# A change to a kernel

A Trainium2 kernel in raw Bass. Each change is traced through the code before it is run; then its result is given, and at the end why.

## The inputs

From the reference program:

~~~python
kernel_name = 'mk_flamingo_gated_d4_seqx_r4_6a131f'
~~~

The reference program's inputs, by name, type and shape:

~~~text
x: float32 [16, 256, 256]
ctx_1024: float32 [16, 256, 256]
mask_BxS2_bk1: bool [16, 256]
g_xattn: float32 [4]
g_ffn: float32 [4]
L0_xattn_Wq: float32 [256, 256]
L0_xattn_Wk: float32 [256, 256]
L0_xattn_Wv: float32 [256, 256]
L0_xattn_Wo: float32 [256, 256]
L0_xattn_lambda_q1: float32 [8]
L0_xattn_lambda_k1: float32 [8]
L0_xattn_lambda_q2: float32 [8]
L0_xattn_lambda_k2: float32 [8]
L0_xattn_subln_w: float32 [16]
L0_ffn_cn_w1: float32 [256, 256]
L0_ffn_cn_b1: float32 [256]
L0_ffn_cn_w2: float32 [256, 128]
L0_ffn_cn_b2: float32 [128]
L0_ffn_cn_w3: float32 [128, 64]
L0_ffn_cn_b3: float32 [64]
L0_ffn_cn_w4: float32 [64, 1]
L0_ffn_cn_b4: float32 [1]
L0_ffn_gc_w1: float32 [256, 128]
L0_ffn_gc_b1: float32 [128]
L0_ffn_gc_w2: float32 [128, 64]
L0_ffn_gc_b2: float32 [64]
L0_ffn_gc_w3: float32 [64, 1]
L0_ffn_gc_b3: float32 [1]
L0_ffn_adaptive_range: float32 [1]
L1_xattn_Wq: float32 [256, 512]
L1_xattn_Wkv: float32 [256, 1024]
L1_xattn_Wo: float32 [512, 256]
L1_xattn_ln_x_g: float32 [256]
L1_xattn_ln_x_b: float32 [256]
L1_xattn_ln_l_g: float32 [256]
L1_xattn_ln_l_b: float32 [256]
L1_xattn_ln_o_g: float32 [256]
L1_xattn_ln_o_b: float32 [256]
L1_ffn_router_w: float32 [256, 8]
L1_ffn_router_b: float32 [8]
L1_ffn_routed_w1: float32 [8, 256, 128]
L1_ffn_routed_w3: float32 [8, 256, 128]
L1_ffn_routed_w2: float32 [8, 128, 256]
L1_ffn_shared_w1: float32 [2, 256, 128]
L1_ffn_shared_w3: float32 [2, 256, 128]
L1_ffn_shared_w2: float32 [2, 128, 256]
L2_xattn_Wq: float32 [256, 256]
L2_xattn_bq: float32 [256]
L2_xattn_Wk: float32 [256, 256]
L2_xattn_bk: float32 [256]
L2_xattn_Wv: float32 [256, 256]
L2_xattn_bv: float32 [256]
L2_xattn_Wo: float32 [256, 256]
L2_xattn_bo: float32 [256]
L2_ffn_q_w: float32 [256, 256]
L2_ffn_q_b: float32 [256]
L2_ffn_k_w: float32 [256, 128]
L2_ffn_k_b: float32 [128]
L2_ffn_v_w: float32 [256, 128]
L2_ffn_v_b: float32 [128]
L2_ffn_o_w: float32 [256, 256]
L2_ffn_o_b: float32 [256]
L2_ffn_router_w: float32 [256, 8]
L2_ffn_router_b: float32 [8]
L2_ffn_w1: float32 [8, 256, 512]
L2_ffn_b1: float32 [8, 512]
L2_ffn_w2: float32 [8, 512, 256]
L2_ffn_b2: float32 [8, 256]
L3_xattn_Wq: float32 [256, 256]
L3_xattn_bq: float32 [256]
L3_xattn_Wk: float32 [256, 256]
L3_xattn_bk: float32 [256]
L3_xattn_Wv: float32 [256, 256]
L3_xattn_bv: float32 [256]
L3_ffn_w1: float32 [1024, 256]
L3_ffn_b1: float32 [1024]
L3_ffn_w2: float32 [256, 1024]
L3_ffn_b2: float32 [256]
~~~

## The kernel

This version passes the check below. Parts that the changes do not touch are left out, as marked.

~~~python
from contextlib import ExitStack
import numpy as np
import concourse.bass as bass
from concourse import mybir
P = 128
BATCH, T, D = 16, 256, 256
SLOTS = 2
PASSES = BATCH // SLOTS
ELEMENTS = SLOTS * PASSES
TT = T // P
FC = D // P
EPS = 1e-5
# ... lines 13 to 34 left out
RESIDENT = [
    ("l0_wq", 512), ("l0_wk", 512), ("l0_wv", 512), ("l0_wo", 512),
    ("ident", 128), ("ones8", 1), ("ones16", 1), ("g_x", 4), ("g_f", 4), ("lam", 32), ("subln", 16),
    ("cn_w1", 512), ("cn_w2", 256), ("cn_w3", 64), ("cn_w4", 1), ("gc_w1", 256), ("gc_w2", 64), ("gc_w3", 1),
# ... lines 39 to 84 left out
SIGNALS = {
    "s_ctxT": ("ctxT",), "s_xt": ("l0.ln", "f0.ln", "l1.cln", "l1.ln", "f1.ln", "l2.ln", "f2.ln", "l3.ln", "f3.ln"), "s_ms": ("l0.norm",),
    "s_xb": ("l2.bias",), "s_vinit": ("l0.init", "l1.init", "l2.init", "f2.init", "l3.init"),
    "s_xnT": ("l0.xT", "f0.xT", "f1.xT", "l2.xT", "f2.xT", "l3.xT", "f3.xT"),
# ... lines 89 to 95 left out
    "s_gm": ("f0.mean",), "s_gw": ("f0.g3",), "s_g": ("f0.g1", "f0.g2", "f0.g3"), "s_hid": ("f0.h1", "f0.h2", "f0.h3"),
    "s_tht": ("f0.t",), "s_cur": ("f0.turn",), "s_cT": ("f0.cT",),
    "s_kvT": ("l1.cT", "l1.xT"), "s_qhi": ("l1.q",), "s_k1hi": ("l1.kc", "l1.kl"), "s_qz": ("l1.q",), "s_k1": ("l1.kc", "l1.kl"), "s_v1": ("l1.vc", "l1.vl"),
    "s_lg": ("f1.lg", "f2.lg"), "s_top": ("f1.lg", "f2.lg"), "s_act": ("f1.gate", "f2.gate"), "s_silu": ("f1.up",),
    "s_up1": ("f1.mul",), "s_uph": ("f2.up",), "s_whi": ("f2.split",), "s_wlo": ("f2.split",), "s_gelu2h": ("f2.up",), "s_gelu2": ("f2.up",), "s_up2": ("f2.part",), "s_xs": ("f2.xs",), "s_gt": ("f2.gate",), "s_cTr": ("f2.cTr",), "s_mla": ("f2.mla",),
    "s_qk3": ("l3.k", "l3.q"), "s_v3": ("l3.v",), "s_hq": ("f3.h",), "s_xfin": ("f3.out",),
}
READ = {
# ... lines 104 to 107 left out
    **{n: "s_aT" for n in SIGNALS["s_aT"]}, **{n.replace(".sum", ".down"): "s_xadd" for n in SIGNALS["s_xadd"]}, "f0.g1": "s_g", "f0.g2": "s_g", "f0.g3": "s_g",
    "f0.h1": "s_hid", "f0.h2": "s_hid", "f0.h3": "s_hid", "f0.t": "s_tht", "f0.cT": "s_cT", "l1.cT": "s_kvT", "l1.xT": "s_kvT",
# ... lines 110 to 129 left out
    for step in values(plan, s):
# ... lines 131 to 134 left out
def experts(n, s, count):
    return [(f"{n}.{what}", s, e) for e in range(count) for what in ("up", "mul" if n == "f1" else "part", "down", "sum")]
def slot_steps(s):
    cycles = [(f"f0.{n}", s, c) for c in (1, 2) for n in ("cT", "h1", "h2", "h3", "t", "turn")]
    return (
        steps_of(s, "l0.ln", "l0.xT", "l0.q", "l0.qs:0", "l0.qs:1") + scores(L0, s) + values(L0, s)
        + steps_of(s, "l1.init", "l0.norm", "l0.oT", "l0.out", "f0.ln", "f0.xT", "f0.mean", "f0.h1:0", "f0.g1", "f0.h2:0", "f0.g2",
                   "f0.h3:0", "f0.g3", "f0.t:0", "f0.turn:0") + cycles
        + steps_of(s, "f0.add", "l1.ln", "l1.xT", "l1.q", "l1.kl", "l1.vl") + probabilities(L1, s)
# ... lines 144 to 147 left out
        + steps_of(s, "l3.init", "f2.oT", "f2.mla", "f2.xs", "f2.lg", "f2.gate", "f2.cTr", "f2.b2") + experts("f2", s, MOE2)
# ... lines 149 to 159 left out
ASIDE = (("pv", "back"), ("mean", "g1", "g2", "g3", "sum"), ("init",), ("down",), ("mul", "part"))
FIRST = ("l0.ln", "l0.xT", "l0.q", "l0.qs", "l0.max", "l0.peak", "l0.shift")
def lists_of(s):
    def aside(step):
        if step[0] in FIRST:
# ... lines 165 to 167 left out
        kinds = [n for n, whats in enumerate(ASIDE) if step[0].split(".")[-1] in whats and step[0] != "l3.pv"]
# ... lines 169 to 225 left out
def numbered(steps):
    return {step: n + 1 for n, step in enumerate(steps)}
# ... lines 228 to 235 left out
EXP_RING = {step: (ring, n) for ring, steps in enumerate(EXP_STEPS) for n, step in enumerate(steps)}
# ... lines 237 to 243 left out
    stage, what = step.split(".") if "." in step else (step, "")
    return 2 if step in WIDE_STEPS or what in WIDE and stage != "l3" else 1
def placed_in_banks():
    at, place, held = 0, {}, [None] * WBANKS
    for step in UNIT_STEPS:
        n = width(step[0])
        if at + n > WBANKS:
            at = 0
        place[step] = at, n, list(dict.fromkeys(x for x in held[at:at + n] if x))
        held[at:at + n] = [step] * n
        at = (at + n) % WBANKS
    return place
BANKS = placed_in_banks()
BEFORE = {"l1": L0, "l2": L1, "f2": L2, "l3": F2}
def build(nc, x_in, ctx_in, mask_in, resident_in, stage_in, moe1_in, moe2_in, out):
    with ExitStack() as ctx:
        def sb(name, shape, dt=F32):
            return ctx.enter_context(nc.sbuf_tensor(name, shape, dt))
        def sem(name):
            return ctx.enter_context(nc.semaphore(name))
        res = sb("res", [P, RESIDENT_COLS])
        at, W_ = 0, {}
        for name, n in RESIDENT[:-len(LATE + LAST)]:
            W_[name] = res[:, at:at + n]
            at += n
        def mat(name, k):
            return W_[name].rearrange("p (k n) -> p k n", k=k)
        sel8q, sel8k, sel16q, sel16k = (sb(n, [P, 2, P], F32R) for n in ("sel8q", "sel8k", "sel16q", "sel16k"))
        w2q = sb("w2q", [P, 8, D], FP8)
        tg = sb("tg", [P, 8])
# ... lines 274 to 279 stand in the diff
        stream = sb("stream", [P, STREAM_COLS])
        stream_lo = over("stream_lo", [P, STREAM_COLS])
        W_["f3_w1"] = stream[:, 0:2048]
        late, at = {}, 0
        for name, n in LATE:
            W_[name] = stream[:, at:at + n]
            late[name] = (at, at + n)
            at += n
        pt = sb("pt", [P, EXPS, 1024])
        mp = sb("mp", [P, TT, 1024])
        tmp = sb("tmp", [P, 512])
        stats = sb("stats", [P, TT, 6])
        mv = sb("mv", [P, TT, 2])
        ve = sb("ve", [P, 32])
        rs = sb("rs", [P, 32])
        nt = sb("nt", [P, 32])
        rc = sb("rc", [P, 32])
        hib = sb("hib", [P, TT, 32], BF16)
        def per_slot(name, shape, dt=F32):
            return [sb(f"{name}{s}", shape, dt) for s in range(SLOTS)] * PASSES
        def shared(name, shape, dt, name2, shape2, dt2=F32):
            first, second = [], []
            for s in range(SLOTS):
                first.append(sb(f"{name}{s}", shape, dt))
# ... lines 304 to 308 left out
        mrows = sb("mrows", [64, T], U8)
        mrow = [mrows[32 * s:32 * s + 1, :] for s in range(SLOTS)] * PASSES
        maskb = per_slot("maskb", [P, T], BF16)
        ctxT = per_slot("ctxT", [P, FC, T])
        xnT, q_xn = shared("xnT", [P, FC, T], F32, "q_xn", [P, 2, T], F32R)
        xt, q_xt = shared("xt", [P, TT, D], F32, "q_xt", [P, 2, T], F32R)
# ... lines 315 to 318 left out
        for s in range(SLOTS):
            k1.append(sb(f"k1{s}", [P, L1_HEADS, L1_KEYS], F32R))
# ... lines 321 to 327 left out
        for s in range(SLOTS):
            va.append(sb(f"va{s}", [P, KT * L1_HEADS * (L1_DIM + 1)]))
            va_hi.append(nc.alloc_sbuf_tensor_at(f"va_hi{s}", [P, MOE2_COLS], F32R, offset=nc.sbuf_base - KT * L1_HEADS * (L1_DIM + 1) * 4))
        va = va * PASSES
        ob, ob_hi, oth, oth_lo = [], [], [], []
        for s in range(SLOTS):
            ob.append(sb(f"ob{s}", [P, 1024]))
            ob_hi.append(over(f"ob_hi{s}", [P, 4, T]))
            oth.append(sb(f"oth{s}", [P, 4, T]))
            oth_lo.append(over(f"oth_lo{s}", [P, 4, T]))
        ob, ob_hi, oth, oth_lo = (b * PASSES for b in (ob, ob_hi, oth, oth_lo))
# ... lines 339 to 341 left out
        x0T = [pt[:, s, 512:1024].rearrange("p (c t) -> p c t", c=FC) for s in range(SLOTS)] * PASSES
# ... lines 343 to 349 left out
        b2q, b2h = W_["f3_b2"], tmp[:, 0:D // 2].bitcast(F16)
# ... lines 351 to 362 left out
        s_setup_act = sem("s_setup_act")
        s_out = sem("s_out")
        S = {n: sem(n) for n in (*COUNT, "s_l1w", "s_f3w", "s_wfull", "s_dve", "s_pool", "s_x0", "s_x1", "s_cx0", "s_cx1", "s_xs0", "s_xs1",
                                 *(f"s_moe1_{n}" for n in range(RING1)), *(f"s_moe2_{n}" for n in range(RING2)))}
        s_x, s_cx, s_xs = ([S[f"{n}{s}"] for s in range(SLOTS)] * PASSES for n in ("s_x", "s_cx", "s_xs"))
        def after(name, step, s, u=0):
            return S[name], COUNT[name][step, s, u]
        def bank_of(step, s, u=0):
            at, n, _ = BANKS[step, s, u]
            return wbanks[:, 512 * at:512 * (at + n)]
        def full(eng, step, s, u=0):
            eng.wait_ge(S["s_wfull"], UNIT[step, s, u])
            return bank_of(step, s, u)
        def exp_buffer(step, s, u):
            ring, n = EXP_RING[step, s, u]
            if ring == 0:
                return pt[:, n % EXPS, :]
            if n % SPREAD_EXPS < EXPS:
                return pt_spread[s][:, n % SPREAD_EXPS, :]
            return (lent_turned if n % SPREAD_EXPS == EXPS else lent_odd)[s][:, :]
        def by_heads(plan, s):
            return va[s][:, 0:1024].rearrange("p (k h d) -> p k h d", k=TT, h=16)
        def by_heads1(s):
# ... lines 386 to 391 stand in the diff
            frm = w[:, :].rearrange("p (b c t) -> p c b t", b=2, c=2)[:, 0:c]
            return to, frm
        def q_low(s, h):
            return (qodd[s][:, h // 2, :] if h % 2 else q_even[s][h // 4][:, h // 2 % 2, :])
        def expert1(e):
            w = stream[:, e % RING1 * MOE1_COLS:(e % RING1 + 1) * MOE1_COLS]
            return (w[:, 0:256].rearrange("p (k n) -> p k n", k=FC), w[:, 256:512].rearrange("p (k n) -> p k n", k=FC),
                    w[:, 512:768].rearrange("p (k n) -> p k n", k=1))
        def expert2(e):
            cols = slice(e % RING2 * MOE2_COLS, (e % RING2 + 1) * MOE2_COLS)
            return va_hi[e % RING2][:, :], stream_lo[:, cols]
        def raw2(e):
            return raw[e % 2][:, :]
        def first_and_second(w):
            return w[:, 0:1024].rearrange("p (k n) -> p k n", k=FC), w[:, 1024:2048].rearrange("p (k n) -> p k n", k=4)
        block = ctx.enter_context(nc.Block())
        def before(s):
            return s - SLOTS
        def pair(s):
            return s - s % SLOTS, s - s % SLOTS + 1
        def pass_of(s):
            return s // SLOTS
        @block.tensor
        def _(pe):
# ... lines 416 to 429 left out
            def transpose_features(w, src, n_chunks=FC):
                return transpose_tokens(w, n_chunks, lambda tt, c: src[:, tt, c * P:(c + 1) * P])
            def transpose_probabilities(w, src, key_tiles):
                for kt in range(key_tiles):
                    for tt in range(TT):
                        mm = pe.transpose(w[:, kt * T + tt * P:kt * T + tt * P + P], src[:, tt, kt * P:(kt + 1) * P], ident)
                return mm
            def by_features(w, weight, act, m0, ms, col0=0):
                for j in range(ms):
                    for k in range(FC):
                        mm = pe.matmul(w[:, col0 + j * T:col0 + j * T + T],
                                       weight[:, k, (m0 + j) * P:(m0 + j + 1) * P], act[:, k, :],
                                       start=(k == 0), stop=(k == FC - 1))
# ... lines 443 to 450 left out
            def spread_attention(plan, what, s, u):
                st = plan.name
                if what in ("k", "q"):
# ... lines 454 to 458 left out
                    weight = mat({"l0": "l0_w", "l2": "l2_w", "f2": "f2_"}[st] + what, FC)
                    filled(by_features(take(st + "." + what, s), weight, act, 0, plan.chunks // 4))
                elif what == "v":
                    act, name = (xnT[s], "f2_v") if plan is F2 else (ctxT[s], st + "_wv")
                    filled(by_tokens(take(st + ".v", s), act, mat(name, FC), P if plan is F2 else D, FC))
                elif what in ("ks", "qs"):
# ... lines 465 to 469 left out
                    for c in range(plan.shifts):
                        for part in range(2):
                            for r in (2 * v, 2 * v + 1):
                                o = 512 * (r % 2) + c * T
                                mm = pe.matmul(w[:, o:o + T], sel[32 * r:32 * r + 32, part, :],
                                               hl[s][32 * r:32 * r + 32, part, c * T:(c + 1) * T],
                                               start=(part == 0), stop=(part == 1))
                    filled(mm)
                elif what == "max":
                    new = (after("s_qsp", st + ".qs", s, 1), after("s_ksp", st + ".ks", s, 1)) if u == 0 else ()
                    w = take(st + ".max", s, u, *new)
# ... lines 481 to 499 left out
            def attention1(what, s, u):
                if what in ("cT", "xT"):
                    w = take("l1." + what, s, 0, after("s_xt", "l1.cln" if what == "cT" else "l1.ln", s))
                    pe.wait_ge(S["s_l1w"], 16 * (pass_of(s) + 1))
                    filled(transpose_features(w, qz[s][:, 0:2, :] if what == "cT" else xt[s]))
                elif what == "q":
                    pe.wait_ge(*after("s_kvT", "l1.xT", s))
                    filled(by_features(take("l1.q", s), mat("l1_wq", FC), kvT[s][:, :, T:2 * T], 0, 4))
                elif what in ("kc", "kl"):
                    o = 0 if what == "kc" else T
                    pe.wait_ge(*after("s_kvT", "l1.cT" if what == "kc" else "l1.xT", s))
                    filled(by_features(take("l1." + what, s), mat("l1_wkv", FC), kvT[s][:, :, o:o + T], 0, 4))
                elif what in ("vc", "vl"):
                    w = take("l1." + what, s)
                    wv = mat("l1_wkv", FC)[:, :, 512:1024]
                    o = 0 if what == "vc" else T
                    filled(by_tokens(w, kvT[s][:, :, o:o + T], wv, 512, FC))
                elif what == "max":
# ... lines 518 to 523 left out
                    for tt in range(TT):
                        for n, q in enumerate((qsp[s][:, u, :], q_low(s, u))):
# ... lines 526 to 566 left out
            def project_out(plan, what, s):
                st = plan.name
                chunks = {"l0": 2, "l1": 4, "l2": 2, "f2": 1}[st]
                if what == "oT":
                    w = take(st + ".oT", s, 0, after("s_o", "l0.norm", s) if plan is L0 else after("s_back", st + ".back", s, plan.backs - 1))
                    filled(transpose_features(w, tokens(ob[s], chunks), chunks))
                else:
                    w = take(st + "." + what, s, 0, after("s_aT", st + ".oT", s))
                    a = kvT[s][:, :, :].rearrange("p a b -> p (a b)").rearrange("p (c t) -> p c t", t=T)
                    filled(by_tokens(w, a, mat(st + "_wo", chunks), D, chunks))
            def ffn_0(what, s, c):
                need = {"g1": ("s_gm", "f0.mean", s), "g2": ("s_g", "f0.g1", s), "g3": ("s_gw", "f0.g3", s),
                        "cT": ("s_cur", "f0.turn", s, c - 1), "h1": ("s_cT", "f0.cT", s, c) if c else ("s_xnT", "f0.xT", s),
                        "h2": ("s_hid", "f0.h1", s, c), "h3": ("s_hid", "f0.h2", s, c), "t": ("s_hid", "f0.h3", s, c)}[what]
                w = take("f0." + what, s, c, after(*need))
                if what == "g1":
                    for k in range(FC):
                        mm = pe.matmul(w[:, 0:1], mat("gc_w1", FC)[:, k, :], gsm[s][:, k:k + 1],
                                       start=(k == 0), stop=(k == FC - 1))
# ... lines 586 to 589 left out
                elif what == "cT":
                    mm = transpose_features(w, tokens(ob[s]) if c == 1 else xt[s])
                elif what == "h1":
                    mm = by_features(w, mat("cn_w1", FC), xnT[s], 0, 2)
                elif what == "h2":
                    mm = by_features(w, mat("cn_w2", FC), oth[s], 0, 1)
# ... lines 596 to 602 left out
            def ffn_1(what, s, e):
                w1, w3, w2 = expert1(e)
                w = take("f1." + what, s, e, *([after("s_xnT", "f1.xT", s)] if what == "lg" else [after("s_up1", "f1.mul", s, e)] if what == "down" else []))
                if what == "lg":
                    filled(by_tokens(w, xnT[s], mat("r1_w", FC), 8, FC))
# ... lines 608 to 613 left out
            def ffn_2(what, s, e):
                need = {"mla": ("s_aT", "f2.oT", s), "lg": ("s_mla", "f2.mla", s), "cTr": ("s_gt", "f2.gate", s),
                        "b2": ("s_cTr", "f2.cTr", s), "down": ("s_up2", "f2.part", s, e), "up": ("s_xs", "f2.xs", s)}[what]
                w = take("f2." + what, s, e, *([after(*need)] if what != "up" or e == 0 else []))
                if what == "mla":
                    for j in range(FC):
                        mm = pe.matmul(w[:, j * T:(j + 1) * T], W_["f2_o"][:, j * P:(j + 1) * P], kvT[s][:, 0, 0:T],
                                       start=True, stop=True)
                elif what == "lg":
                    mm = by_tokens(w, xnT[s], mat("r2_w", FC), 8, FC)
# ... lines 624 to 630 left out
                elif what == "up":
# ... lines 632 to 637 left out
                    for j in range(4):
                        parts = [(wt, a, k) for wt, a in ((hi, xhi), (lo, xhi), (hi, xlo)) for k in range(FC)]
                        for n, (wt, a, k) in enumerate(parts):
# ... lines 641 to 644 left out
                else:
                    hi, lo = (first_and_second(p)[1] for p in expert2(e))
                    for tt in range(TT):
                        parts = [(a, wt, k) for a, wt in ((ob_hi[s], hi), (oth_lo[s], hi), (ob_hi[s], lo)) for k in range(4)]
                        for n, (a, wt, k) in enumerate(parts):
# ... lines 650 to 652 left out
            def layer_3(what, s):
# ... lines 654 to 656 left out
                if what == "k":
                    mm = by_features(w, mat("l3_wk", FC), ctxT[s], 0, 2)
                elif what == "v":
                    mm = by_tokens(w, ctxT[s], mat("l3_wv", FC), D, FC)
                elif what == "q":
                    mm = by_features(w, mat("l3_wq", FC), xnT[s], 0, 2)
                elif what == "max":
                    mm = by_tokens(w, qk3[s][:, 0:2, :], qk3[s][:, 2:4, :], T, FC)
# ... lines 665 to 669 left out
            def ffn_3(what, s, c):
                w = take("f3." + what, s, c, after("s_xnT", "f3.xT", s) if what == "h" else after("s_hq", "f3.h", s, 1))
                if what == "h":
                    pe.wait_ge(S["s_f3w"], 16 * (pass_of(s) + 1))
                    filled(by_features(w, mat("f3_w1", FC), xnT[s], 4 * c, 4))
                else:
                    hq = ob[s][:, 0:512].bitcast(FP8).rearrange("p (m t) -> p m t", m=8)
# ... lines 677 to 679 left out
            for step, s, u in SCHEDULE:
# ... lines 681 to 690 left out
                elif what == "xT" and stage != "l1":
                    w = take(step, s, 0, after("s_xt", stage + ".ln", s))
                    filled(transpose_features(w, x0[s] if stage == "l0" else xt[s]))
# ... lines 694 to 705 left out
                elif stage == "f0":
# ... lines 707 to 714 left out
        def _(act):
# ... lines 716 to 718 left out
            def chunks_of(w, n=FC):
                return w[:, 0:n * T].rearrange("p (c t) -> p c t", c=n)
            def biased(dst, w, bias, n, func=ACT.Identity, **more):
                for c in range(n):
                    h = act.activation(dst[:, c, :], w[:, c * T:(c + 1) * T], func, bias=bias[:, c:c + 1], **more)
                return h
            def spread_attention(plan, what, s, u):
# ... lines 726 to 741 left out
                elif what == "qs":
# ... lines 743 to 745 left out
                    to, frm = spread_views(plan, qsp[s], w, u ^ (s % 2))
                    evac(to, frm, "s_qsp")
# ... lines 748 to 751 left out
                elif what == "ks":
# ... lines 753 to 757 left out
                    to, frm = spread_views(plan, ksp[s], w, u ^ (s % 2))
                    act.activation(to, frm, ACT.Identity, bias=W_["ones8" if plan.rows == 32 else "ones16"])\
# ... lines 760 to 785 left out
            for step, s, u in SCHEDULE:
                stage, what = step.split(".") if "." in step else (step, "")
                if (step, s, u) == FIRST_LATE:
                    act.wait_ge(s_res, 16)
                    for j, (name, a) in enumerate((("g_x", 0), ("g_f", 4))):
                        act.activation(tg[:, a:a + 4], W_[name], ACT.Tanh).then_inc(s_setup_act, 1)
# ... lines 792 to 816 left out
                elif step == "f0.g1":
                    w = full(act, step, s)
                    act.activation(gsm[s][:, 2:3], w[:, 0:1], ACT.Gelu, bias=W_["gc_b1"]).then_inc(S["s_g"], 1)
                elif step == "f0.g2":
                    w = full(act, step, s)
                    act.activation(gsm[s][0:64, 3:4], w[0:64, 0:1], ACT.Gelu, bias=W_["gc_b2"][0:64, :]).then_inc(S["s_g"], 1)
                elif step == "f0.g3":
                    act.wait_ge(*after("s_g", "f0.g2", s))
# ... lines 825 to 827 left out
                elif step == "f0.cT":
                    evac(xnT[s][:, :, :], chunks_of(full(act, step, s, u)), "s_cT")
                elif step == "f0.h1":
                    biased(oth[s], full(act, step, s, u), W_["cn_b1"], 2, ACT.Gelu).then_inc(S["s_hid"], 1)
                elif step == "f0.h2":
                    biased(oth[s][:, 2:3, :], full(act, step, s, u), W_["cn_b2"], 1, ACT.Gelu).then_inc(S["s_hid"], 1)
                elif step == "f0.h3":
                    w = full(act, step, s, u)
                    act.activation(oth[s][0:64, 3, :], w[0:64, 0:T], ACT.Gelu, bias=W_["cn_b3"][0:64, :]).then_inc(S["s_hid"], 1)
                elif step == "f0.t":
# ... lines 838 to 840 left out
                elif step in ("l1.cT", "l1.xT"):
# ... lines 842 to 845 left out
                    for c in range(FC):
# ... lines 847 to 886 left out
                elif step == "f2.mla":
                    biased(xnT[s], full(act, step, s), W_["f2_ob"], FC).then_inc(S["s_mla"], 1)
# ... lines 889 to 902 left out
                elif step in ("l3.q", "l3.k"):
# ... lines 904 to 907 left out
                    biased(qk3[s][:, o:o + 2, :], w, W_["l3_b" + what], FC).then_inc(S["s_qk3"], 1)
# ... lines 909 to 929 left out
                elif step == "f3.h":
                    hq = ob[s][:, 0:512].bitcast(FP8).rearrange("p (m t) -> p m t", m=8)
# ... lines 932 to 934 left out
        def _(dve):
            chain = [0]
            def link(ins):
                chain[0] += 1
                ins.then_inc(S["s_dve"], 1)
                dve.wait_ge(S["s_dve"], chain[0])
            def signal(ins, name, step, s, u=0):
                ins.then_inc(S[name], 1)
                dve.wait_ge(*after(name, step, s, u))
            def stats_of(src, to):
                for tt in range(TT):
                    h = dve.bn_stats(stats[:, tt, :], src(tt))
                link(h)
                for tt in range(TT):
                    h = dve.bn_aggr(to[:, tt, :], stats[:, tt, :])
                return h
            def rsqrt(v, y):
                t = nt[:, 0:v.shape[-1]]
                link(dve.tensor_scalar(y.bitcast(I32), v.bitcast(I32), -0.5, RSQRT_MAGIC, ALU.mult, ALU.add))
                for _ in range(3):
                    link(dve.scalar_tensor_tensor(t, y, -0.5, y, ALU.mult, ALU.mult))
                    link(dve.tensor_tensor(t, t, v, ALU.mult))
                    link(dve.scalar_tensor_tensor(y, t, 1.5, y, ALU.add, ALU.mult))
            def rsqrt_pair(v, half, y):
                t = nt[:, 0:TT]
                link(dve.tensor_scalar(y.bitcast(I32), v.bitcast(I32), -0.5, RSQRT_MAGIC, ALU.mult, ALU.add))
                for _ in range(3):
                    for tt in range(TT):
# ... lines 963 to 969 stand in the diff
                link(dve.tensor_scalar(half, mv[:, :, 1], EPS, -0.5, ALU.add, ALU.mult))
                rsqrt_pair(v, half, r)
                if twice:
                    once = rc[:, 0:TT]
                    link(dve.tensor_copy(once, r))
                    link(dve.tensor_tensor(v, once, once, ALU.mult))
                    link(dve.tensor_tensor(v, v, mv[:, :, 1], ALU.mult))
                    link(dve.tensor_scalar(v, v, EPS, None, ALU.add))
                    link(dve.tensor_scalar(half, v, -0.5, None, ALU.mult))
# ... lines 979 to 985 stand in the diff
                for tt in range(TT):
                    h = dve.scalar_tensor_tensor(x[s][:, tt, :], w[:, tt * stride:tt * stride + D], gate_ap(tt), x[s][:, tt, :],
                                                 ALU.mult, ALU.add)
                signal(h, "s_xadd", step, s, u)
            def spread_attention(plan, what, s, u):
                st = plan.name
                if what in ("k", "q"):
                    n = plan.chunks // 4
                    w = bank_of(st + "." + what, s)
                    dve.wait_ge(*after("s_hi", st + "." + what, s))
                    for c in range(n):
                        lo, hi, t = hl[s][:, 1, c * T:(c + 1) * T], hl[s][:, 0, c * T:(c + 1) * T].bitcast(F32), w[:, c * T:(c + 1) * T]
                        if plan is L0:
                            h = dve.tensor_tensor(lo, t, hi, ALU.subtract)
                        else:
                            b = W_[("l2_b" + what) if plan is L2 else ("f2_" + what + "b")]
                            h = dve.scalar_tensor_tensor(lo, t, b[:, c:c + 1], hi, ALU.add, ALU.subtract)
                    h.then_inc(S["s_lo"], 1)
                elif what == "v":
                    w = full(dve, st + ".v", s)
                    dve.wait_ge(*after("s_vinit", st + ".init", s))
                    dd = 8 if plan is F2 else 16
                    for kt in range(TT):
                        src = w[:, kt * 16 * dd:(kt + 1) * 16 * dd].rearrange("p (h d) -> p h d", d=dd)
                        dst = by_heads(plan, s)[:, kt, :, 0:dd]
                        h = dve.tensor_tensor(dst, src, W_["l2_bv" if plan is L2 else "f2_vb"].rearrange("p (h d) -> p h d", d=dd), ALU.add)
# ... lines 1012 to 1017 left out
                elif what == "peak":
# ... lines 1019 to 1030 left out
                    dve.tensor_tensor(g[:, :, :, aug + 1], hb, m, ALU.subtract).then_inc(S["s_mp"], 1)
                elif what == "shift":
                    w = full(dve, st + ".shift", s, u)
                    q = qsp[s][:, 4 * u:4 * u + 4, :]
                    dve.tensor_tensor(q, q.bitcast(F32), w[:, :].rearrange("p (c t) -> p c t", t=T), ALU.add).then_inc(S["s_qaug"], 1)
            def back(plan, s, k):
# ... lines 1037 to 1039 left out
                if plan is L1:
# ... lines 1041 to 1043 left out
                    o = ob[s][:, :].rearrange("p (t n i d) -> p t n i d", t=TT, n=2, i=4)
# ... lines 1045 to 1047 left out
                    signal(h, "s_back", "l1.back", s, k)
                    return
                dd = 8 if plan is F2 else 16
                link(dve.reciprocal(rc[:, 0:32], w[:, :].rearrange("p (n d) -> p n d", d=32)[:, :, dd]))
                if plan is L0:
                    odd = rc[:, 0:32].rearrange("p (n two) -> p n two", two=2)[:, :, 1]
                    link(dve.tensor_scalar(odd, odd, nlam[:, 0:1], None, ALU.mult))
                    y = tmp[:, :].rearrange("p (n d) -> p n d", d=16)
                    signal(dve.tensor_tensor(y, w[:, :].rearrange("p (n d) -> p n d", d=32)[:, :, 0:16],
                                             rc[:, 0:32].unsqueeze(2).to_broadcast([P, 32, 16]), ALU.mult), "s_back", "l0.back", s, k)
                    y = tmp[:, :].rearrange("p (i t h w d) -> p i t h w d", i=4, t=TT, h=2, w=2)
                    o = ob[s][:, 0:512].rearrange("p (t n i h d) -> p t n i h d", t=TT, n=2, i=4, h=2)
                    for tt in range(TT):
                        h = dve.tensor_tensor(o[:, tt, k], y[:, :, tt, :, 0, :], y[:, :, tt, :, 1, :], ALU.add)
                    link(h)
                else:
                    v = w[:, :].rearrange("p (i t h d) -> p i t h d", i=4, t=TT, h=4)
                    r = rc[:, 0:32].rearrange("p (i t h) -> p i t h", i=4, t=TT)
                    o = ob[s][:, 0:TT * 16 * dd].rearrange("p (t i h d) -> p t i h d", t=TT, i=4, h=4)
                    for tt in range(TT):
                        h = dve.tensor_tensor(o[:, tt], v[:, :, tt, :, 0:dd],
                                              r[:, :, tt, :].unsqueeze(3).to_broadcast([P, 4, 4, dd]), ALU.mult)
                    signal(h, "s_back", plan.name + ".back", s, k)
            def turn0(s, cyc):
                cu = tokens(ob[s])
                old, new = (xt[s], cu) if cyc % 2 == 0 else (cu, xt[s])
                g = gsm[s]
# ... lines 1075 to 1091 stand in the diff
                y = tmp[:, :].rearrange("p (t c) -> p t c", t=TT)
                h = normalise(y, w[:, 0:TT * D].rearrange("p (t c) -> p t c", t=TT))
                signal(h, "s_xadd", "l1.out", s)
                link(dve.tensor_tensor(y, y, l1g.unsqueeze(1).to_broadcast([P, TT, D]), ALU.mult))
                link(dve.tensor_tensor(y, y, l1b.unsqueeze(1).to_broadcast([P, TT, D]), ALU.add))
                link(dve.tensor_tensor(x[s][:, :, :], x[s][:, :, :], y, ALU.add))
            def top_two(step, s, lg, bias):
                g = gsm[s]
                w = full(dve, step, s)
                signal(dve.tensor_tensor(lg, w[:, 0:16].rearrange("p (t n) -> p t n", t=TT),
                                         W_[bias].unsqueeze(1).to_broadcast([P, TT, 8]), ALU.add), "s_lg", step, s)
                for tt in range(TT):
                    h = dve.max(g[:, 32 + 8 * tt:40 + 8 * tt], lg[:, tt, :])
                link(h)
                for tt in range(TT):
                    h = dve.max_index(g[:, 48 + 8 * tt:56 + 8 * tt].bitcast(U32), g[:, 32 + 8 * tt:40 + 8 * tt], lg[:, tt, :])
                link(h)
                idx = g[:, 48:64].bitcast(U32).rearrange("p (t n) -> p t n", t=TT)
                link(dve.tensor_copy(g[:, 60:64].rearrange("p (t n) -> p t n", t=TT), idx[:, :, 0:2]))
                return g[:, 32:48].rearrange("p (t n) -> p t n", t=TT)
            def gate1(s):
                g = gsm[s]
                at = g[:, 60:64]
                dve.wait_ge(*after("s_act", "f1.gate", s))
                dve.tensor_scalar(g[:, 6:8], g[:, 4:6], 0.5, 0.5, ALU.mult, ALU.add)
                link(dve.tensor_scalar(g[:, 8:10], g[:, 4:6], -0.5, 0.5, ALU.mult, ALU.add))
                link(dve.tensor_scalar(g[:, 6:10], g[:, 6:10], tg[:, 5:6], None, ALU.mult))
# ... lines 1119 to 1124 left out
                link(dve.tensor_tensor(gate[s][:, :, :], gate[s][:, :, :], g[:, 16:32].rearrange("p (t n) -> p t n", t=TT), ALU.add))
            def gate2(s):
# ... lines 1127 to 1133 left out
                link(dve.tensor_reduce(g[:, 0:2], ex, AX_X, ALU.add))
                link(dve.reciprocal(g[:, 2:4], g[:, 0:2]))
                link(dve.tensor_tensor(ex, ex, g[:, 2:4].unsqueeze(2).to_broadcast([P, TT, 8]), ALU.mult))
                link(dve.tensor_tensor(gate[s][:, :, :], gate[s][:, :, :], second, ALU.add))
                link(dve.tensor_tensor(gate[s][:, :, :], gate[s][:, :, :], ex, ALU.mult))
                link(dve.tensor_reduce(g[:, 4:6], gate[s][:, :, :], AX_X, ALU.add))
                link(dve.tensor_scalar(g[:, 4:6], g[:, 4:6], 1e-8, None, ALU.add))
                link(dve.reciprocal(g[:, 6:8], g[:, 4:6]))
                link(dve.tensor_scalar(g[:, 6:8], g[:, 6:8], tg[:, 6:7], 0.3, ALU.mult, ALU.mult))
                signal(dve.tensor_tensor(gate[s][:, :, :], gate[s][:, :, :], g[:, 6:8].unsqueeze(2).to_broadcast([P, TT, 8]), ALU.mult),
# ... lines 1144 to 1147 left out
            def once(ins):
                count[0] += 1
                ins.then_inc(setup_chain, 1)
                dve.wait_ge(setup_chain, count[0])
            sg = stream
            dve.wait_ge(s_sel, 16)
            for j, t in enumerate((sel8q, sel8k, sel16q, sel16k)):
                h = dve.tensor_copy(t[:, :, :], sg[:, 256 * j:256 * j + 256].rearrange("p (a b) -> p a b", a=2))
            h.then_inc(s_select, 1)
            def rest_of_setup():
                dve.wait_ge(s_res, 16)
                dve.memset(first_row[:, :], 0.0)
                for s in range(SLOTS):
                    dve.memset(maskb[s][:, :], 0.0)
                dve.memset(mp[:, :, :], 0.0)
                lam = W_["lam"].rearrange("p (n d) -> p n d", n=4)
                for j in range(2):
                    once(dve.tensor_tensor(tmp[:, 8 * j:8 * j + 8], lam[:, 2 * j, :], lam[:, 2 * j + 1, :], ALU.mult))
                    once(dve.tensor_reduce(nlam[:, j:j + 1], tmp[:, 8 * j:8 * j + 8], AX_X, ALU.add))
                once(dve.memset(first_row[0:1, :], 1.0))
                once(dve.tensor_reduce(tmp[:, 16:32], W_["ident"].rearrange("p (g d) -> p d g", d=16), AX_X, ALU.add))
                once(dve.tensor_tensor(tmp[:, 16:32], tmp[:, 16:32], W_["subln"], ALU.mult))
                once(dve.tensor_reduce(tmp[:, 32:33], tmp[:, 16:32], AX_X, ALU.add))
# ... lines 1171 to 1176 stand in the diff
                dve.tensor_copy(w2q[:, :, :], sg[:, 2048:4096].rearrange("p (a b) -> p a b", a=8), saturate=False).then_inc(s_setup, 1)
                dve.wait_ge(s_setup, 1)
                dve.wait_ge(s_setup_act, 2)
                once(dve.tensor_scalar(l1g, W_["lno_g"], tg[:, 1:2], None, ALU.mult))
                once(dve.tensor_scalar(l1b, W_["lno_b"], tg[:, 1:2], None, ALU.mult))
                dve.tensor_scalar(l2bo, W_["l2_bo"], tg[:, 2:3], None, ALU.mult).then_inc(s_setup, 1)
                dve.wait_ge(s_setup, 2)
                dve.wait_ge(s_setup_act, 3)
                once(dve.tensor_tensor(nlam[:, 0:1], nlam[:, 3:4], nlam[:, 2:3], ALU.subtract))
                dve.tensor_scalar(nlam[:, 0:1], nlam[:, 0:1], LAMBDA_INIT, None, ALU.subtract).then_inc(s_setup, 1)
                dve.wait_ge(s_setup, 3)
            for step, s, u in SCHEDULE:
                if (step, s, u) == FIRST_LATE:
                    rest_of_setup()
                stage, what = step.split(".") if "." in step else (step, "")
                if what == "ln":
                    if stage == "l0":
                        dve.wait_ge(s_xs[s], 16 * (pass_of(s) + 1))
                        signal(normalise(x0[s], x0[s]), "s_xt", step, s)
# ... lines 1196 to 1202 stand in the diff
                    back(PLANS[stage], s, u)
                elif step == "l0.norm":
                    dve.wait_ge(*after("s_back", "l0.back", s, L0.backs - 1))
                    o = ob[s][:, 0:512].rearrange("p (n d) -> p n d", d=16)
                    y = tmp[:, :].rearrange("p (n d) -> p n d", d=16)
                    link(dve.tensor_tensor(y, o, o, ALU.mult))
                    link(dve.tensor_reduce(ve[:, :], y, AX_X, ALU.add))
                    link(dve.tensor_scalar(ve[:, :], ve[:, :], 1.0 / 16, EPS, ALU.mult, ALU.add))
                    rsqrt(ve[:, :], rs[:, :])
                    signal(dve.tensor_copy(rms[s][:, :], rs[:, :]), "s_ms", step, s)
                elif step == "l0.out":
                    dve.wait_ge(s_x[s], 32 * (pass_of(s) + 1))
                    dve.tensor_scalar(maskb[s][0:1, :], mrow[s], 1.0, -MASKED, ALU.subtract, ALU.mult)
                    add_to_x(step, s, u, lambda tt: tg[:, 0:1])
                elif step == "f0.mean":
                    dve.wait_ge(*after("s_xnT", "f0.xT", s))
                    link(dve.tensor_reduce(gsm[s][:, 0:2], xnT[s][:, :, :], AX_X, ALU.add))
                    dve.tensor_scalar(gsm[s][:, 0:2], gsm[s][:, 0:2], 1.0 / T, None, ALU.mult).then_inc(S["s_gm"], 1)
                elif step == "f0.turn":
# ... lines 1222 to 1228 stand in the diff
                    signal(normalise(qz[s], cx[s]), "s_xt", step, s)
                elif step == "l1.q":
                    w = full(dve, step, s)[:, :].rearrange("p (c t) -> p c t", t=T)
                    for part in q_even[s]:
                        dve.memset(part[64:128].bitcast(F32), 0.0)
                    dve.wait_ge(*after("s_qhi", step, s))
                    for n, part in enumerate(q_even[s]):
                        dve.scalar_tensor_tensor(part[0:64], w[0:64, 2 * n:2 * n + 2], -1.0 / L1_DIM,
                                                 qsp[s][0:64, 4 * n:4 * n + 4:2, :].bitcast(F32), ALU.mult, ALU.subtract)
                    h = dve.scalar_tensor_tensor(qodd[s][64:128], w[64:128], -1.0 / L1_DIM, qsp[s][64:128, 1::2, :].bitcast(F32),
                                                 ALU.mult, ALU.subtract)
                    h.then_inc(S["s_qz"], 1)
                elif step in ("l1.kc", "l1.kl"):
                    o = 0 if what == "kc" else T
                    w = bank_of(step, s)[:, :].rearrange("p (c t) -> p c t", t=T)
                    dve.wait_ge(*after("s_k1hi", step, s))
                    for odd in range(2):
                        r, other = slice(64 * odd, 64 * odd + 64), slice(64 - 64 * odd, 128 - 64 * odd)
                        h = dve.tensor_tensor(k1[s][other, odd::2, o:o + T], w[r], k1[s][r, odd::2, o:o + T].bitcast(F32), ALU.subtract)
                    h.then_inc(S["s_k1"], 1)
                elif step == "l1.max":
                    w = full(dve, step, s, u)
                    dve.tensor_reduce(mx[s][:, :, u], w[:, :].rearrange("p (t k) -> p t k", t=TT), AX_X, ALU.min)\
# ... lines 1252 to 1254 left out
                elif step == "f1.lg":
                    g = gsm[s]
                    top = top_two(step, s, g[:, 16:32].rearrange("p (t n) -> p t n", t=TT), "r1_b")
                    dve.tensor_tensor(g[:, 2:4], top[:, :, 0], top[:, :, 1], ALU.subtract).then_inc(S["s_top"], 1)
# ... lines 1259 to 1266 left out
                elif step == "f1.sum":
                    r = u - (MOE1 - MOE1_ROUTED)
                    add_to_x(step, s, u, lambda tt: tg[:, 5:6] if r < 0 else gate[s][:, tt, r:r + 1])
                elif step == "l2.out":
                    full(dve, "l2.out", s)
                    dve.wait_ge(*after("s_xb", "l2.bias", s))
                    add_to_x(step, s, u, lambda tt: tg[:, 2:3])
                elif step == "f2.hs":
                    link(dve.scalar_tensor_tensor(x[s][:, :, :], xt[s][:, :, :], tg[:, 6:7], x[s][:, :, :], ALU.mult, ALU.add))
                elif step == "f2.lg":
                    lg = gsm[s][:, 0:16].rearrange("p (t n) -> p t n", t=TT)
                    top = top_two(step, s, lg, "r2_b")
                    dve.tensor_tensor(lg, lg, top[:, :, 0:1].to_broadcast([P, TT, 8]), ALU.subtract).then_inc(S["s_top"], 1)
                elif step == "f2.gate":
                    gate2(s)
                elif step == "f2.b2":
                    w = full(dve, step, s)
                    signal(dve.tensor_tensor(x[s][:, :, :], x[s][:, :, :], w[:, 0:512].rearrange("p (t c) -> p t c", t=TT), ALU.add),
                           "s_xadd", step, s)
                elif step == "f2.split":
# ... lines 1287 to 1291 left out
                    dve.tensor_tensor(lo, raw2(u), hi.bitcast(F32), ALU.subtract).then_inc(S["s_wlo"], 1)
                elif step == "f2.xs":
                    dve.wait_ge(*after("s_mla", "f2.mla", s))
                    link(dve.tensor_copy(qodd[s][:, 0:2, :], xnT[s][:, :, :]))
                    dve.tensor_tensor(qodd[s][:, 2:4, :], xnT[s][:, :, :], qodd[s][:, 0:2, :].bitcast(F32), ALU.subtract)\
                       .then_inc(S["s_xs"], 1)
                elif step == "f2.part":
                    for c, ready in ((0, "s_gelu2h"), (2, "s_gelu2")):
                        dve.wait_ge(*after(ready, "f2.up", s, u))
                        link(dve.tensor_copy(ob_hi[s][:, c:c + 2, :], oth[s][:, c:c + 2, :]))
                        h = dve.tensor_tensor(oth_lo[s][:, c:c + 2, :], oth[s][:, c:c + 2, :], ob_hi[s][:, c:c + 2, :].bitcast(F32), ALU.subtract)
# ... lines 1303 to 1305 left out
                elif step == "l3.v":
                    w = full(dve, step, s)
                    dve.wait_ge(*after("s_vinit", "l3.init", s))
                    dve.tensor_tensor(v3[s][:, :, 0:D], w[:, 0:512].rearrange("p (t c) -> p t c", t=TT),
                                      W_["l3_bv"].unsqueeze(1).to_broadcast([P, TT, D]), ALU.add).then_inc(S["s_v3"], 1)
                elif step == "l3.max":
                    w = full(dve, step, s)
                    link(dve.tensor_reduce(mx3[s][:, :, 0], w[:, 0:512].rearrange("p (t k) -> p t k", t=TT), AX_X, ALU.max))
                    signal(dve.tensor_scalar(mx3[s][:, :, 0], mx3[s][:, :, 0], -1.0 / 16, None, ALU.mult), "s_mx", step, s)
                elif step == "l3.pv":
                    w = full(dve, step, s)
                    link(dve.reciprocal(rc[:, 0:2], w[:, :].rearrange("p (t n) -> p t n", t=TT)[:, :, D]))
                    link(dve.tensor_scalar(rc[:, 0:2], rc[:, 0:2], tg[:, 3:4], None, ALU.mult))
                    add_to_x(step, s, u, lambda tt: rc[:, tt:tt + 1], stride=512)
                elif step == "f3.out":
                    w = full(dve, step, s)
                    q16 = tmp[:, 0:256].bitcast(F16).rearrange("p (t c) -> p t c", t=TT)
                    signal(dve.tensor_tensor(q16, w[:, 0:512].rearrange("p (t c) -> p t c", t=TT),
                                             b2q.unsqueeze(1).to_broadcast([P, TT, D]), ALU.add), "s_xadd", step, s)
                    signal(dve.scalar_tensor_tensor(x[s][:, :, :], q16, tg[:, 7:8], x[s][:, :, :], ALU.mult, ALU.add),
                           "s_xfin", step, s)
        @block.gpsimd
        def _(pool):
            chain = [0]
            def link(ins):
                chain[0] += 1
                ins.then_inc(S["s_pool"], 1)
                pool.wait_ge(S["s_pool"], chain[0])
# ... lines 1334 to 1353 left out
            for step, s, u in SCHEDULE:
# ... lines 1355 to 1359 left out
                elif step == "l0.norm":
                    o = ob[s][:, 0:512].rearrange("p (n d) -> p n d", d=16)
                    pool.wait_ge(*after("s_ms", step, s))
                    pool.tensor_tensor(o, o, rms[s][:, :].unsqueeze(2).to_broadcast([P, 32, 16]), ALU.mult).then_inc(S["s_o"], 1)
                elif step == "l2.bias":
                    pool.wait_ge(*after("s_xt", "l2.ln", s))
                    pool.tensor_tensor(x[s][:, :, :], x[s][:, :, :], l2bo.unsqueeze(1).to_broadcast([P, TT, D]), ALU.add)\
                        .then_inc(S["s_xb"], 1)
        @block.sync
        def _(sp):
# ... lines 1370 to 1380 left out
            for p in range(PASSES):
# ... lines 1382 to 1400 left out
                if p + 1 < PASSES:
                    for s in both:
                        sp.wait_ge(*after("s_ctxT", "ctxT", s))
                        sp.wait_ge(*after("s_xt", "l1.cln", s))
# ... lines 1405 to 1452 left out
def _select(rows, dim, parts):
    m = np.zeros((32, P), np.float32)
    for g in range(P // rows):
        for part in parts:
            for d in range(dim):
                m[dim * g + d, rows * g + part * dim + d] = 1.0
    return np.tile(m, (4, 1))
def _resident(a):
# ... lines 1461 to 1470 left out
    parts = {
# ... lines 1472 to 1475 left out
        "cn_w1": _columns(a["L0_ffn_cn_w1"]), "cn_w2": _columns(a["L0_ffn_cn_w2"]), "cn_w3": a["L0_ffn_cn_w3"],
        "cn_w4": _padded(a["L0_ffn_cn_w4"]), "gc_w1": _columns(a["L0_ffn_gc_w1"]), "gc_w2": a["L0_ffn_gc_w2"],
# ... lines 1478 to 1535 left out
~~~

## The check

Each version is built for the chip and then run in the instruction-level simulator with its race detector on. The run must end, and the outputs must be finite and agree with the reference within bounds. A version can fail by a data race, a semaphore race, a deadlock, NaN or inf, wrong values, a read of memory that it has not written, or a refusal by the build. The simulator fills memory that was never written with NaN and refuses most reads of bytes that still belong to an earlier tile.

## Change 1, to the kernel above

~~~diff
--- before.py
+++ after.py
@@ -274,6 +274,7 @@
         nlam = sb("nlam", [P, 4])
         subw = sb("subw", [P, 1])
         halfb = sb("halfb", [P, 2])
+        ranges = sb("ranges", [P, 4])
         first_row = sb("first_row", [P, P], BF16)
         def over(name, shape):
             return nc.alloc_sbuf_tensor_at(name, shape, F32R, offset=nc.sbuf_base - int(np.prod(shape[1:])) * 4)
@@ -386,6 +387,8 @@
             return va[s][:, :].rearrange("p (k h d) -> p k h d", k=KT, h=L1_HEADS)
         def tokens(buf, chunks=FC):
             return buf[:, 0:TT * chunks * P].rearrange("p (t c) -> p t c", t=TT)
+        def natural(row):
+            return row.rearrange("p (b a d) -> p a b d", b=2, a=2)
         def spread_views(plan, buf, w, j):
             c = plan.shifts
             to = buf[:, 0:4 * c, :].rearrange("p (c j b) t -> p c j b t", c=c, j=2)[:, :, j]
@@ -963,7 +966,7 @@
                         h = dve.scalar_tensor_tensor(t[:, tt:tt + 1], y[:, tt:tt + 1], y[:, tt:tt + 1], half[:, tt:tt + 1], ALU.mult, ALU.mult)
                     link(h)
                     link(dve.scalar_tensor_tensor(y, t, 1.5, y, ALU.add, ALU.mult))
-            def normalise(dst, src, twice=False):
+            def normalise(dst, src, twice=False, quarters=False):
                 v, half, r = ve[:, 0:TT], ve[:, TT:2 * TT], rs[:, 0:TT]
                 link(stats_of(lambda tt: src[:, tt, :], mv))
                 dve.tensor_scalar(v, mv[:, :, 1], EPS, None, ALU.add)
@@ -979,7 +982,10 @@
                     rsqrt_pair(v, half, r)
                     link(dve.tensor_tensor(r, r, once, ALU.mult))
                 for tt in range(TT):
-                    h = dve.tensor_scalar(dst[:, tt, :], src[:, tt, :], mv[:, tt, 0:1], r[:, tt:tt + 1], ALU.subtract, ALU.mult)
+                    to, frm = dst[:, tt, :], src[:, tt, :]
+                    if quarters:
+                        to, frm = natural(to), frm.rearrange("p (a b d) -> p a b d", a=2, b=2)
+                    h = dve.tensor_scalar(to, frm, mv[:, tt, 0:1], r[:, tt:tt + 1], ALU.subtract, ALU.mult)
                 return h
             def add_to_x(step, s, u, gate_ap, stride=D):
                 w = full(dve, step.replace(".sum", ".down"), s, u)
@@ -1075,17 +1081,17 @@
                 th, c, m = g[:, 6 + 2 * cyc:8 + 2 * cyc], g[:, 16:18], g[:, 18:20]
                 if cyc == 0:
                     dve.wait_ge(*after("s_g", "f0.g3", s))
-                    link(dve.tensor_scalar(g[:, 5:6], g[:, 4:5], 0.7, None, ALU.mult))
+                    dve.tensor_scalar(g[:, 20:21], g[:, 4:5], ranges[:, 2:3], -0.1, ALU.mult, ALU.add)
+                    link(dve.tensor_scalar(g[:, 5:6], g[:, 4:5], ranges[:, 1:2], 0.1, ALU.mult, ALU.add))
                 dve.wait_ge(*after("s_tht", "f0.t", s, cyc))
                 if cyc:
                     dve.wait_ge(*after("s_cur", "f0.turn", s, cyc - 1))
-                link(dve.tensor_scalar(c, th, 0.3, g[:, 5:6], ALU.mult, ALU.add))
-                link(dve.tensor_scalar(c, c, W_["range"], 0.1, ALU.mult, ALU.add))
-                link(dve.tensor_scalar(m, c, -1.0, None, ALU.mult))
+                dve.tensor_scalar(c, th, ranges[:, 0:1], g[:, 5:6], ALU.mult, ALU.add)
+                link(dve.tensor_scalar(m, th, ranges[:, 3:4], g[:, 20:21], ALU.mult, ALU.add))
                 for tt in range(TT):
-                    for j, (frm, k) in enumerate(((2, c), (3, m), (0, m), (1, c))):
-                        h = dve.scalar_tensor_tensor(new[:, tt, 64 * j:64 * j + 64], old[:, tt, 64 * frm:64 * frm + 64],
-                                                      k[:, tt:tt + 1], old[:, tt, 64 * j:64 * j + 64], ALU.mult, ALU.add)
+                    o, n = (buf[:, tt, :].rearrange("p (q d) -> p q d", q=4) for buf in (old, new))
+                    dve.scalar_tensor_tensor(n[:, 0::3, :], o[:, 1:3, :], c[:, tt:tt + 1], o[:, 0::3, :], ALU.mult, ALU.add)
+                    h = dve.scalar_tensor_tensor(n[:, 1:3, :], o[:, 0::3, :], m[:, tt:tt + 1], o[:, 1:3, :], ALU.mult, ALU.add)
                 h.then_inc(S["s_cur"], 1)
             def out1(s):
                 w = full(dve, "l1.out", s)
@@ -1171,6 +1177,19 @@
                 once(dve.tensor_scalar(subw[:, :], tmp[:, 32:33], 1.0 - LAMBDA_INIT, None, ALU.mult))
                 once(dve.tensor_scalar(halfb[:, 0:1], W_["cn_b4"], 0.5, None, ALU.mult))
                 once(dve.tensor_scalar(halfb[:, 1:2], W_["gc_b3"], 0.5, None, ALU.mult))
+                quarters = (mat("cn_w1", FC), tmp[64:128, 0:256]), (mat("gc_w1", FC), tmp[64:128, 256:384])
+                for w, spare in quarters:
+                    h = dve.tensor_copy(spare, w[64:128, 0, :])
+                once(h)
+                for w, spare in quarters:
+                    h = dve.tensor_copy(w[64:128, 0, :], w[0:64, 1, :])
+                once(h)
+                for w, spare in quarters:
+                    h = dve.tensor_copy(w[0:64, 1, :], spare)
+                once(h)
+                for j, part in enumerate((0.3, 0.7, -0.7, -0.3)):
+                    h = dve.tensor_scalar(ranges[:, j:j + 1], W_["range"], part, None, ALU.mult)
+                once(h)
                 once(dve.tensor_copy(b2h, W_["f3_b2"]))
                 once(dve.tensor_copy(b2q, b2h))
                 dve.wait_ge(s_stage, 16)
@@ -1196,7 +1215,7 @@
                     else:
                         if stage in ("l2", "l3"):
                             dve.wait_ge(*after("s_xadd", *(("f1.sum", s, MOE1 - 1) if stage == "l2" else ("f2.sum", s, MOE2 - 1))))
-                        signal(normalise(xt[s], x[s], stage == "l1"), "s_xt", step, s)
+                        signal(normalise(xt[s], x[s], stage == "l1", quarters=stage == "f0"), "s_xt", step, s)
                 elif step in ("l2.v", "f2.v") or stage in ("l0", "l2", "f2") and what in ("k", "q", "max", "peak", "shift"):
                     spread_attention(PLANS[stage], what, s, u)
                 elif what == "back":
@@ -1222,7 +1241,12 @@
                     turn0(s, u)
                 elif step == "f0.add":
                     dve.wait_ge(*after("s_cur", "f0.turn", s, 2))
-                    link(dve.scalar_tensor_tensor(x[s][:, :, :], tokens(ob[s]), tg[:, 4:5], x[s][:, :, :], ALU.mult, ALU.add))
+                    for tt in range(TT):
+                        to = x[s][:, tt, :].rearrange("p (a b d) -> p a b d", a=2, b=2)
+                        frm = natural(tokens(ob[s])[:, tt, :])
+                        for a in range(2):
+                            h = dve.scalar_tensor_tensor(to[:, a, :, :], frm[:, a, :, :], tg[:, 4:5], to[:, a, :, :], ALU.mult, ALU.add)
+                    link(h)
                 elif step == "l1.cln":
                     dve.wait_ge(s_cx[s], 16 * (pass_of(s) + 1))
                     full(dve, "l0.exp", s, L0.units - 1)
~~~

### Trace

1. Hunks, in order.
 - New SBUF tensor `ranges`, [P, 4] fp32, before `first_row`.
 - New view helper `natural(row)`, which splits 256 columns as (b a d) and presents them as a, b, d.
 - `normalise` gains `quarters`, and its final write may go through that view.
 - `turn0` has new coefficients in `g[:, 5]`, `g[:, 20]`, `g[:, 16:18]` and `g[:, 18:20]`, and two instructions per token tile instead of four.
 - Setup swaps 64-row blocks of `cn_w1` and `gc_w1` through `tmp[64:128]`, then fills `ranges`.
 - The `ln` call passes `quarters` for stage `f0`.
 - `f0.add` becomes four instructions through permuted views.
 No semaphore name is added.

2. What order does `f0.ln` write? `frm` is "(a b d)", so element (a, b) is natural quarter 2a+b. `to` is "(b a d)" seen as a, b, d, so that element sits at position 2b+a. The positions hold q0, q2, q1, q3. Both operands have shape [128, 2, 2, 64]. The destination steps are 64, 128, 1. Three free dims on one engine operand already occur in `o[:, tt, k]`, which has dims i, h, d. An operand has 4-D room in the ISA layout that the Trainium skill's SBUF page describes, so this operand fits it. `dst` is `xt[s]` and `src` is `x[s]`, different buffers.

3. Does the rotation keep its pairs? The old code gives q0 += c·q2, q1 += m·q3, q2 += m·q0, q3 += c·q1. The new first instruction writes `n[:, 0::3]`, positions 0 and 3, from `o[:, 1:3]`, positions 1 and 2. So position 0 (q0) gets c·position 1 (q2), and position 3 (q3) gets c·position 2 (q1). The second writes positions 1 and 2 from `o[:, 0::3]`: q2 gets m·q0 and q1 gets m·q3. All four pairs agree. `0::3` over four selects 0 and 3, inside the row, and both sides are [128, 2, 64].

4. Are the coefficients equal? Old: c = (0.3·th + 0.7·g4)·range + 0.1. `ranges` is filled by `(0.3, 0.7, -0.7, -0.3)` times `W_["range"]`. Then `g[:, 5]` = 0.7·range·g4 + 0.1 and c = 0.3·range·th + g5, the same value. `g[:, 20]` = −0.7·range·g4 − 0.1 and m = −0.3·range·th + g20 = −c. Signs and columns 0, 1, 2, 3 match. The two pointer scalars in each c and m instruction are fp32 on their own inputs, and an immediate mixed with a pointer is allowed.

5. Is `g[:, 20:21]` free and ordered? `th` uses columns 6 to 11 for cycles 0, 1, 2; c and m use 16 to 19. Column 20 is reused only by `f1.lg` in `g[:, 16:32]`, which comes after `f0.add`, on the same engine. Its write is not linked itself, but the next instruction is: `link(... g[:, 5:6] ...)`. Does waiting on the second cover the first? The Trainium skill's PSUM page says the VectorE queue is strict FIFO, and its VectorE page says the next op starts only after the pipe drains, while a semaphore is still needed for a read-after-write. Here the wait on the later op stands before any reader, so both writes are behind it. The c write without its own wait is followed by the linked m write, and c is first read after that link.

6. Cycles by hand. Cycle 0: old is `xt[s]`, new is `tokens(ob[s])`. Cycle 1: old is `ob`, new is `xt`. Cycle 2: `xt` to `ob`. Old and new never alias, so the two instructions per tile do not depend on each other. `h` is the last of four, and `h.then_inc(S["s_cur"], 1)` remains one increment per cycle. Cycles 1 and 2 begin with the wait on `s_cur` of cycle − 1, which covers rereading the previous new and overwriting c and m. In cycle 1 the write into `xt` follows the PE read of `xt` for `f0.xT`, because `s_tht` of `f0.t` comes from a chain through `f0.h1`, which itself needs `f0.xT`.

7. Who else reads the permuted data? `f0.xT` transposes `xt`; `f0.cT` transposes `ob` or `xt`. Both put position order into `xnT`. Its readers are `f0.mean` (per feature, so `gsm` columns 0:2 are permuted) then `g1` with `gc_w1`, and `h1` with `cn_w1`. Both weights are permuted in setup. Outputs of h1 and g1 are not in the permuted dimension, so biases and later weights stay.

8. Is the weight swap the matching one? `by_features` and `g1` pair `weight[:, k, :]` with chunk k. Chunk 0 must hold q0, q2 and chunk 1 q1, q3. Setup saves `w[64:128, 0]` (q1), writes `w[0:64, 1]` (q2) over it, then writes q1 into `w[0:64, 1]`. It matches. Widths: `cn_w1` has 512/2 = 256 columns, spare `0:256`; `gc_w1` has 256/2 = 128, spare `256:384`. Neither spare overlaps the other, and `tmp` has 512.

9. Ordering of the swap. Each of the three phases is two copies followed by `once(h)`, which waits on the later copy, so copy 1 of each phase is behind it too. The earlier `tmp[:, 32:33]` was read by `subw` under `once`. The next `tmp` writer, `once(dve.tensor_copy(b2h, ...))`, comes after phase three's wait. The copies have one SBUF input each, and those of phases two and three move between partition starts 64 and 0; a partition shift by 64 is also what `k1[other, ...]` from `w[r]` does, and start partitions 0 and 64 with 64 rows are quadrant aligned. No copy can be the earlier instruction of the two-input quadrant hang, since no copy has two inputs.

10. Could PE read `cn_w1` or `gc_w1` before or during the swap? `h1` waits for `s_xnT` of `f0.xT`, which needs `s_xt` from VectorE's `f0.ln`. `rest_of_setup` runs at `FIRST_LATE`. The definition is left out, but `l0.back` already uses `nlam`, computed there, so setup precedes `f0.ln` in VectorE order with all its waits. Are the weights loaded before the swap? `dve.wait_ge(s_res, 16)` opens setup. `lam` and `subln` precede `cn_w1` in `RESIDENT` and are already read behind that wait, as are `cn_b4` and `gc_b3`. The loading DMA lines are left out.

11. Are they reloaded each pass, undoing the swap? `f0.h1` has no per-pass wait such as `s_l1w` or `s_f3w` have, and setup runs once. The printed lines give no reload of these names.

12. `f0.add`: `to` is x in natural (a, b); `frm` reads position 2b+a, which holds quarter 2a+b. So x receives its own quarter. Each instruction has shape [128, 2, 64], in1 and out are identical patterns, and the four outputs are disjoint. The last is linked.

13. Space: `ranges` holds 16 bytes a partition. The total cannot be formed from the print. `over` measures back from the current `sbuf_base`, immediately after its host tensor, so earlier growth shifts both together.

14. Weighing. No fault was found. The riskiest new access is the in-place swap of `cn_w1` and `gc_w1`, closed by the three `once(h)` waits and, toward PE, by `s_xt` of `f0.ln`. What remains is the hidden load split and the space total. The forecast is a pass.

Verdict before the run: it passes the check (chance of passing: 90 in 100).

### Result

The version passed the check. It also gave the right result on a Trainium2 chip.

## Why change 1 passed

A near version was refused by the build:

~~~text
AssertionError: scalar_tensor_tensor: in0 lowers to [[1024, 128], [64, 2], [128, 2], [1, 64]], which has 3 free dimensions of more than one element; the compiler back end takes at most two besides the partition dimension (contiguous dimensions merge: slice or rearrange the operand so that they do, or issue one scalar_tensor_tensor per outer index) (the compiler back end: "ScalarTensorTensor instruction requires 2D or 3D inputs")
  line 1555, in kernel: build(nc, *args)
  line 937, in build: @block.vector
  line 1246, in _: h = dve.scalar_tensor_tensor(xs, natural(tokens(ob[s])[:, tt, :]), tg[:, 4:5], xs, ALU.mult, ALU.add)
~~~

From that version to this one:

~~~diff
--- before.py
+++ after.py
@@ -1243,6 +1243,8 @@
                     dve.wait_ge(*after("s_cur", "f0.turn", s, 2))
                     for tt in range(TT):
-                        xs = x[s][:, tt, :].rearrange("p (a b d) -> p a b d", a=2, b=2)
-                        h = dve.scalar_tensor_tensor(xs, natural(tokens(ob[s])[:, tt, :]), tg[:, 4:5], xs, ALU.mult, ALU.add)
+                        to = x[s][:, tt, :].rearrange("p (a b d) -> p a b d", a=2, b=2)
+                        frm = natural(tokens(ob[s])[:, tt, :])
+                        for a in range(2):
+                            h = dve.scalar_tensor_tensor(to[:, a, :, :], frm[:, a, :, :], tg[:, 4:5], to[:, a, :, :], ALU.mult, ALU.add)
                     link(h)
                 elif step == "l1.cln":
~~~

The permuted order must be undone in `f0.add`, and the operand shape there was the easiest thing to get wrong. The near version passed `natural(tokens(ob[s])[:, tt, :])` whole to `scalar_tensor_tensor`. Its message gives the lowered in0 as `[[1024, 128], [64, 2], [128, 2], [1, 64]]`. Steps 64, 128 and 1 cannot merge, so three free dimensions remain, and the build allows this instruction two. That rule comes from the message.

The passing lines add `for a in range(2)` and use `frm[:, a, :, :]`, which leaves b at step 128 and d at step 1. `to[:, a, :, :]` is 128 contiguous columns. The pairing is unchanged: position 2b+a goes to quarter 2a+b.

In `normalise` the same view keeps three free dimensions on the output of `dve.tensor_scalar`, and the build accepted it. The limit is thus the instruction's own. The general 4-D operand layout on the SBUF page does not grant those dimensions to every instruction.

The values also depend on the weights. The three copy phases, each closed by `once(h)`, put q0, q2 in chunk 0 and q1, q3 in chunk 1 of `cn_w1` and `gc_w1`, matching the permuted features. In `turn0`, `0::3` and `1:3` keep the old pairs with at most two free dimensions.

The trace in hindsight. The forecast was right. Steps 3, 8, 9 and 12 decided the values and the order, but no step found the limit of two free dimensions. Step 12 gives the shape [128, 2, 64] without testing it against such a rule.

Step 2 is false in "already occur in `o[:, tt, k]`": there i, h and d are contiguous and merge into one run of 128. The inputs `y[:, :, tt, :, 0, :]` and `y[:, :, tt, :, 1, :]` are the ones with three (steps 128, 32, 1).

Step 5 is false in "reused only by `f1.lg`": `gate1` also reads `g[:, 16:32]`. Its "starts only after the pipe drains" omits the page's exception: a next op that is not held starts earlier.

Steps 10, 11 and 13 rested partly on left-out lines. The result settles that the weights arrive, stay swapped and fit.

To carry over. When a change permutes columns through a rearranged view, lower each operand to merged steps and counts and test it against the limit of that instruction: here `scalar_tensor_tensor` takes two free dimensions, while `tensor_scalar` was accepted with three.
